# A change to a kernel

A Trainium2 kernel in raw Bass. Each change is traced through the code before it is run; then its result is given, and at the end why.

## The inputs

From the reference program:

~~~python
kernel_name = 'mk_gnn_resnorm_d4_gnn_r64_1dfcb5'
~~~

The reference program's inputs, by name, type and shape:

~~~text
x: float32 [100000, 64]
src: int32 [50000]
dst: int32 [50000]
edge_type_200: int32 [50000]
edge_weight: float32 [50000]
L0_gnn_relation_embed: float32 [200, 64]
L0_gnn_W_h: float32 [64, 256]
L0_gnn_W_t: float32 [64, 256]
L0_gnn_W_r: float32 [64, 256]
L0_gnn_att_h: float32 [4, 64]
L0_gnn_att_t: float32 [4, 64]
L0_gnn_att_r: float32 [4, 64]
L0_gnn_W_o: float32 [256, 64]
L1_gnn_W: float32 [64, 64]
L1_gnn_b: float32 [64]
L1_gnn_gamma: float32 [64]
L1_gnn_beta: float32 [64]
L2_gnn_W: float32 [3, 64, 64]
L2_gnn_bias: float32 [64]
L3_gnn_W_lin: float32 [64, 64]
L3_gnn_b_lin: float32 [64]
L3_gnn_eps: float32 [1]
L3_gnn_W1: float32 [64, 64]
L3_gnn_gamma: float32 [64]
L3_gnn_beta: float32 [64]
L3_gnn_W2: float32 [64, 64]
~~~

## The kernel

This version passes the check below. Parts that the changes do not touch are left out, as marked.

~~~python
from contextlib import ExitStack, contextmanager
import concourse.bass as bass
from concourse import mybir
P = 128
N = 100000
E = 50000
D = 64
H = 4
R = 200
BLK = 256
NBLK = 392
NP = BLK * NBLK
J = NP // P
# ... lines 14 to 28 left out
class Chain:
    def __init__(self, eng, sem, base=0):
        self.eng, self.sem, self.base, self.n = eng, sem, base, 0
    def link(self, ins):
        self.n += 1
        ins.then_inc(self.sem, 1)
        self.eng.wait_ge(self.sem, self.base + self.n)
# ... lines 36 to 58 left out
def wait(eng, sem, value):
    if not (isinstance(value, int) and value <= 0):
        eng.wait_ge(sem, value)
SPENT = []
@contextmanager
def semaphore(nc, name):
    handle = nc.alloc_semaphore(name=name)
    yield handle
    SPENT.append(handle)
def recycle(nc):
    nc.clear_and_free_semaphores(SPENT)
    SPENT.clear()
    nc.all_engine_barrier()
class Tensors:
    pass
def tensors(nc, ctx):
    t = Tensors()
    def sb(name, shape, dt=F32):
        return ctx.enter_context(nc.sbuf_tensor(name, shape, dt))
    def dram(name, shape, dt=F32):
        return nc.dram_tensor(name, shape, dt).ap()
    t.iota = sb("iota", [P, NBLK], F16)
    t.ident = sb("ident", [P, P])
    t.before = sb("before", [P, P], F16)
    t.notbefore = sb("notbefore", [P, P], F16)
    t.beforef = sb("beforef", [P, P])
    t.beforea = sb("beforea", [P, 2, BLK])
    t.ones = sb("ones", [P, P])
    t.base_lo = sb("base_lo", [P, 2, BLK])
    t.base_hi = sb("base_hi", [P, 2, NBLK])
    t.by_lo_s = dram("by_lo_s", [EP, 4])
    t.by_lo_t = dram("by_lo_t", [EP, 2])
    t.sorted_s = dram("sorted_s", [EP, 4])
    t.sorted_t = dram("sorted_t", [EP, 2])
    t.turned = sb("turned", [Q, 2, 4, BLK])
    t.xe = dram("xe", [NP, D + 1])
    t.in_degree = dram("in_degree", [NP, 1])
    return t
def constants(nc, t):
    with ExitStack() as ctx:
        diff = ctx.enter_context(nc.sbuf_tensor("diff", [P, BLK], I32))
        row = ctx.enter_context(nc.sbuf_tensor("row", [P, NBLK], I32))
        made = ctx.enter_context(semaphore(nc, "iotas_made"))
        block = ctx.enter_context(nc.Block())
        @block.gpsimd
        def _(pool):
            nc.gpsimd.iota(diff[:], [[1, BLK]], base=0, channel_multiplier=-1).then_inc(made, 1)
            nc.gpsimd.iota(row[:], [[1, NBLK]], base=0, channel_multiplier=0).then_inc(made, 1)
        @block.vector
        def _(dve):
            dve.wait_ge(made, 2)
            nc.vector.tensor_copy(t.iota[:], row[:])
            nc.vector.memset(t.ones[:], 1.0)
            nc.vector.tensor_scalar(t.ident[:], diff[:, 0:P], 0.0, None, ALU.is_equal)
            nc.vector.tensor_scalar(t.before[:], diff[:, 0:P], 0.0, None, ALU.is_gt)
            nc.vector.tensor_scalar(t.notbefore[:], diff[:, 0:P], 0.0, None, ALU.is_le)
            nc.vector.tensor_scalar(t.beforef[:], diff[:, 0:P], 0.0, None, ALU.is_gt)
            nc.vector.tensor_scalar(t.beforea[:, 0, :], diff[:], 0.0, None, ALU.is_gt)
            nc.vector.tensor_scalar(t.beforea[:, 1, :], diff[:], float(P), None, ALU.is_gt)
def digits(dve, link, key_i, lo, hi, tmp):
    link(dve.tensor_scalar(tmp, key_i, BLK - 1, None, ALU.bitwise_and))
    link(dve.tensor_copy(lo, tmp))
    link(dve.tensor_scalar(tmp, key_i, 8, None, ALU.logical_shift_right))
    link(dve.tensor_copy(hi, tmp))
def histogram(nc, t, x, lo, hi):
    with ExitStack() as ctx:
        def sb(name, shape, dt=F32):
            return ctx.enter_context(nc.sbuf_tensor(name, shape, dt))
        def sem(name):
            return ctx.enter_context(semaphore(nc, name))
        SLOTS = 4
        oh = sb("onehots", [P, SLOTS, 2, BLK + NBLK], F16)
        zeros = sb("hist_zeros", [P, NBLK], F16)
        blank = sb("blank", [P, H * D])
        cnt = sb("counts", [P, 2, 2, NBLK])
        rows = sb("row_sums", [P, 4])
        rowsb = sb("row_sums_b", [P, 4, P])
        incl = sb("inclusive", [P, NBLK])
        node = sb("node_rows", [P, 2, 2, NBLK])
        flag = sb("node_flags", [P, 2, NBLK])
        ps = ctx.enter_context(nc.psum_tensor("hist_ps", [P, 8, 512], F32))
        ready = sem("onehots_ready")
        used = sem("onehots_used")
        zero = sem("hist_zero")
        chain = sem("hist_chain")
# ... lines 144 to 162 stand in the diff
                for u in range(SLOTS):
                    wait(dve, used, i * SLOTS + u + 3 - SLOTS)
                    for k in range(2):
                        nc.vector.tensor_scalar(oh[:, u, k, 0:BLK], t.iota[:, 0:BLK],
                                                lo[:, k, bass.ds(i * SLOTS + u, 1)], None, ALU.is_equal)
                        last = nc.vector.tensor_scalar(oh[:, u, k, BLK:], t.iota[:],
                                                       hi[:, k, bass.ds(i * SLOTS + u, 1)], None, ALU.is_equal)
                    last.then_inc(ready, 1)
            dve.wait_ge(used, TILES + 2)
            c = Chain(dve, chain)
            for k in range(2):
                c.link(nc.vector.tensor_copy(cnt[:, k, :, :], ps[:, 2 * k:2 * k + 2, 0:NBLK]))
                c.link(nc.vector.tensor_reduce(rows[:, 2 * k:2 * k + 2], cnt[:, k, :, :], AX.X, ALU.add))
                for m in range(2):
                    c.link(nc.vector.tensor_scalar(rowsb[:, 2 * k + m, :], t.ones[:],
                                                   rows[:, 2 * k + m:2 * k + m + 1], None, ALU.mult))
            for k in range(2):
                dve.wait_ge(pe, 2 * k + 1)
                c.link(nc.vector.tensor_copy(t.base_lo[:, k, :], ps[:, 4, 0:BLK]))
                c.link(nc.vector.tensor_tensor_scan(incl[:], t.ones[:, 0:1].to_broadcast([P, NBLK]), ps[:, 5, 0:NBLK],
                                                    0.0, ALU.mult, ALU.add))
                c.link(nc.vector.tensor_tensor(t.base_hi[:, k, :], incl[:], ps[:, 5, 0:NBLK], ALU.subtract))
                if k == 0:
                    dve.wait_ge(pe, 2)
                    for m in range(2):
                        c.link(nc.vector.tensor_tensor(node[:, 0, m, :], ps[:, 6 + m, 0:NBLK], t.base_hi[:, 0, :], ALU.add))
                        c.link(nc.vector.tensor_scalar(flag[:, m, :], cnt[:, 0, m, :], 0.0, None, ALU.is_gt))
                        c.link(nc.vector.tensor_tensor(node[:, 0, m, :], node[:, 0, m, :], cnt[:, 0, m, :], ALU.add))
                        c.link(nc.vector.scalar_tensor_tensor(node[:, 0, m, :], node[:, 0, m, :], -1.0 - NONE,
                                                              flag[:, m, :], ALU.add, ALU.mult))
                        c.link(nc.vector.tensor_scalar(node[:, 0, m, :], node[:, 0, m, :], NONE, None, ALU.add))
            for k in range(2):
                for g in range(4):
                    dve.wait_ge(pe, 3 + 4 * k + g + 1)
                    c.link(nc.vector.tensor_copy(t.turned[:, k, g, :], ps[0:Q, 4 + g, 0:BLK]))
        @block.tensor
        def _(pe_):
            pe_.wait_ge(zero, 1)
            for k in range(2):
                for m in range(2):
                    ins = nc.tensor.matmul(ps[:, 2 * k + m, 0:NBLK], zeros[:, 0:P], zeros[:],
                                           start=True, stop=False, skip_group_check=True)
                ins.then_inc(used, 1)
            @repeat(pe_, TILES // SLOTS)
            def _(i):
                for u in range(SLOTS):
                    pe_.wait_ge(ready, i * SLOTS + u + 1)
                    for k in range(2):
                        for m in range(2):
                            ins = nc.tensor.matmul(ps[:, 2 * k + m, 0:NBLK], oh[:, u, k, m * P:(m + 1) * P],
                                                   oh[:, u, k, BLK:], start=False, stop=False, skip_group_check=True)
                    ins.then_inc(used, 1)
            for k in range(2):
                pe_.wait_ge(chain, [8, 11][k])
                for m in range(2):
                    nc.tensor.matmul(ps[:, 4, 0:BLK], rowsb[:, 2 * k + m, :], t.beforea[:, m, :], start=m == 0, stop=m == 1)
                for m in range(2):
                    ins = nc.tensor.matmul(ps[:, 5, 0:NBLK], t.ones[:], cnt[:, k, m, :], start=m == 0, stop=m == 1)
                ins.then_inc(pe, 1)
                if k == 0:
                    nc.tensor.matmul(ps[:, 6, 0:NBLK], t.beforef[:], cnt[:, 0, 0, :], start=True, stop=True)
                    nc.tensor.matmul(ps[:, 7, 0:NBLK], t.ones[:], cnt[:, 0, 0, :], start=True, stop=False)
                    nc.tensor.matmul(ps[:, 7, 0:NBLK], t.beforef[:], cnt[:, 0, 1, :], start=False, stop=True).then_inc(pe, 1)
            for k in range(2):
                for g in range(4):
                    pe_.wait_ge(chain, 24 if k == 0 else 24 + g + 1)
                    for m in range(2):
                        src = node[:, 0, m, :] if k == 0 else cnt[:, 1, m, :]
                        ins = nc.tensor.transpose(ps[0:Q, 4 + g, m * P:(m + 1) * P],
                                                  src[:, g * Q:(g + 1) * Q], t.ident[:])
# ... lines 233 to 238 stand in the diff
def radix_pass(nc, t, name, pay, dig, width, base, dst, ends=False):
    W = [4, 2]
    with ExitStack() as ctx:
        def sb(n, shape, dt=F32):
            return ctx.enter_context(nc.sbuf_tensor(f"{name}_{n}", shape, dt))
        def sem(n):
            return ctx.enter_context(semaphore(nc, f"{name}_{n}"))
        oh = sb("onehot", [P, 2, 2, width], F16)
        junk = sb("junk", [P, 2, 2, width])
        pos = sb("pos", [P, 2, 2, CT])
        pos_i = sb("pos_i", [P, 2, 2, CT], I32)
        stage = [sb(f"stage{k}", [P, 2, CT, W[k]]) for k in range(2)]
        acc = ctx.enter_context(nc.psum_tensor(f"{name}_acc", [P, 2, 512], F32))
        ready, counted, freed, picked = ([sem(f"{n}{k}") for k in range(2)] for n in
                                         ("onehot_ready", "counted", "onehot_free", "picked"))
        posok = sem("positions_ready")
        staged, passed = sem("staged"), sem("passed")
        sent = [sem("sent0"), sem("sent1")]
        copied = sem("copied")
        block = ctx.enter_context(nc.Block())
        B = 2 * CT
        @block.sync
        def _(sp):
            if ends:
                at = t.xe.rearrange("(g q a) w -> q g a w", g=4, q=Q)
                for g in range(4):
                    sp.dma_start(at[:, g, :, D:D + 1], t.turned[:, 0, g, :].unsqueeze(2), allow_slow_non_contiguous=True).then_inc(copied, 16)
                sp.wait_ge(copied, 64)
        @block.vector
        def _(dve):
            def onehot(i, n, k):
                wait(dve, freed[k], i * B + n)
                nc.vector.tensor_scalar(oh[:, n % 2, k, :], t.iota[:, 0:width], dig[:, k, bass.ds(i * B + n, 1)], None,
                                        ALU.is_equal).then_inc(ready[k], 1)
            @repeat(dve, PAIRS)
            def _(i):
                for k in range(2):
                    onehot(i, 0, k)
                for u in range(2):
                    wait(dve, sent[u], i * 16 * 2 * CT)
                    for c in range(CT):
                        n = u * CT + c
                        for k in range(2):
                            if n + 1 < B:
                                onehot(i, n + 1, k)
                            dve.wait_ge(counted[k], i * B + n + 1)
                            nc.vector.tensor_tensor_reduce(junk[:, n % 2, k, :], oh[:, n % 2, k, :], acc[:, k, 0:width],
                                                           1.0, 0.0, ALU.mult, ALU.add,
                                                           pos[:, u, k, c:c + 1]).then_inc(picked[k], 1)
                    for k in range(2):
                        dve.wait_ge(picked[k], i * B + (u + 1) * CT)
                    nc.vector.tensor_copy(pos_i[:, u, :, :], pos[:, u, :, :]).then_inc(posok, 1)
        @block.tensor
        def _(pe):
            for k in range(2):
                nc.tensor.matmul(acc[:, k, 0:width], t.ident[:], base[:, k, :], start=True, stop=False,
                                 skip_group_check=True).then_inc(freed[k], 1)
            @repeat(pe, PAIRS)
            def _(i):
                for n in range(B):
                    for k in range(2):
                        if n > 0 or not isinstance(i, int):
                            pe.wait_ge(picked[k], i * B + n)
                            nc.tensor.matmul(acc[:, k, 0:width], t.notbefore[:], oh[:, (n - 1) % 2, k, :],
                                             start=False, stop=False, skip_group_check=True).then_inc(freed[k], 1)
                        pe.wait_ge(ready[k], i * B + n + 1)
                        nc.tensor.matmul(acc[:, k, 0:width], t.before[:], oh[:, n % 2, k, :],
                                         start=False, stop=False, skip_group_check=True).then_inc(counted[k], 1)
        @block.scalar
        def _(act):
            @repeat(act, PAIRS)
            def _(i):
                for u in range(2):
                    wait(act, sent[u], i * 16 * 2 * CT)
                    for k in range(2):
                        ins = nc.scalar.copy(stage[k][:, u, :, :], pay[k][:, bass.ds(i * B + u * CT, CT), 0:W[k]])
                    ins.then_inc(staged, 1)
        @block.gpsimd
        def _(pool):
            @repeat(pool, PAIRS)
# ... lines 319 to 330 left out
def sort_edges(nc, t, x, src, dst, etype, weight):
    with ExitStack() as ctx:
        def sb(name, shape, dt=F32):
            return ctx.enter_context(nc.sbuf_tensor(name, shape, dt))
# ... lines 335 to 341 left out
        with ExitStack() as c2:
            loaded = c2.enter_context(semaphore(nc, "edges_loaded"))
            chain = c2.enter_context(semaphore(nc, "digit_chain"))
# ... lines 345 to 363 left out
        with ExitStack() as c2:
            loaded = c2.enter_context(semaphore(nc, "by_lo_loaded"))
            chain = c2.enter_context(semaphore(nc, "digit2_chain"))
# ... lines 367 to 380 left out
def add_tensors(nc, ctx, t):
    def sb(name, shape, dt=F32):
        return ctx.enter_context(nc.sbuf_tensor(name, shape, dt))
# ... lines 384 to 411 left out
    t.sum0 = dram("sum0", [NP + 512, D + 1])
    t.sum_s = dram("sum_s", [NP + 512, D])
    t.sum_t = dram("sum_t", [NP + 512, D])
    t.cheb_msg = dram("cheb_msg", [TILES // CT, P, CT * D])
    t.cheb_rows = dram("cheb_rows", [EP + P, D])
def segment_scan(nc, t, name, factor, adds, outs, reverse, biggest=False):
# ... lines 418 to 423 left out
    with ExitStack() as ctx:
# ... lines 425 to 429 left out
        chain = ctx.enter_context(semaphore(nc, f"{name}_chain"))
# ... lines 431 to 461 left out
def to_tiles(nc, t, name, rows, outs):
    F = len(rows)
    with ExitStack() as ctx:
        flat = ctx.enter_context(nc.sbuf_tensor(f"{name}_flat", [Q, F, 4, P], F32))
        ps = ctx.enter_context(nc.psum_tensor(f"{name}_ps", [P, 2, 512], F32))
        loaded = ctx.enter_context(semaphore(nc, f"{name}_loaded"))
# ... lines 468 to 471 left out
        def _(sp):
            for f in range(F):
                sp.dma_start(flat[:, f], rows[f].rearrange("(c q p) -> q c p", c=4, q=Q)).then_inc(loaded, 16)
# ... lines 475 to 488 left out
def edge_fields(nc, t):
    with ExitStack() as ctx:
        def sb(name, shape, dt=F32):
            return ctx.enter_context(nc.sbuf_tensor(name, shape, dt))
# ... lines 493 to 507 left out
        with ExitStack() as c2:
            ps = c2.enter_context(nc.psum_tensor("field_ps", [P, 3, 512], F32))
            loaded = c2.enter_context(semaphore(nc, "rows_loaded"))
            ends = c2.enter_context(semaphore(nc, "key_ends_set"))
            chain = c2.enter_context(semaphore(nc, "field_chain"))
# ... lines 513 to 524 left out
            def _(sp):
# ... lines 526 to 528 left out
                for k in range(2):
                    rows = sums[k].rearrange("(p j) w -> p j w", p=P)
                    sp.dma_start(keys[1:P, k, 0:1], rows[0:P - 1, TILES - 1, 0:1], allow_slow_non_contiguous=True).then_inc(loaded, 16)
                    sp.dma_start(keys[0:P - 1, k, TILES + 1:TILES + 2], rows[1:P, 0, 0:1], allow_slow_non_contiguous=True).then_inc(loaded, 16)
# ... lines 533 to 546 left out
            def _(dve):
# ... lines 548 to 578 left out
                for k, (span, node) in enumerate(((t.span_s, t.fix_node_s), (t.span_t, t.fix_node_t))):
# ... lines 580 to 595 left out
                    c.link(nc.vector.scalar_tensor_tensor(d, row[:], float(NP), first, ALU.add, ALU.subtract))
# ... lines 597 to 602 left out
    with ExitStack() as ctx:
        tmp = ctx.enter_context(nc.sbuf_tensor("dinv_tmp", [P, 2, TILES], F32))
        chain = ctx.enter_context(semaphore(nc, "dinv_chain"))
# ... lines 606 to 631 left out
def weights(nc, ctx, t, w):
    def sb(name, shape, dt=F32):
        return ctx.enter_context(nc.sbuf_tensor(name, shape, dt))
# ... lines 635 to 648 left out
    t.rows = sb("rows", [1, 4, 2 * D])
# ... lines 650 to 653 left out
    with ExitStack() as c2:
        def tmp(name, shape):
            return c2.enter_context(nc.sbuf_tensor(name, shape, F32))
        def sem(name):
            return c2.enter_context(semaphore(nc, name))
# ... lines 659 to 667 left out
        cleared, loaded, chain, pe_done, act_done = sem("w_cleared"), sem("w_loaded"), sem("w_chain"), sem("w_pe"), sem("w_act")
# ... lines 669 to 676 left out
        for h in (0, 1):
            half = slice(h * D, (h + 1) * D)
# ... lines 679 to 690 left out
        def _(sp):
            sp.wait_ge(cleared, 1)
# ... lines 693 to 695 left out
        def _(dve):
            for a in (t.dense0, t.dense1, t.dense2, t.dense3, t.out3, t.center2, t.rows):
                nc.vector.memset(a[:], 0.0)
            nc.vector.memset(t.att[:], 0.0).then_inc(cleared, 1)
            dve.wait_ge(cleared, 1)
# ... lines 701 to 717 left out
            up, down = slice(0, D), slice(D, P)
# ... lines 719 to 727 left out
            for m in range(2):
                centred([(t.wo_c[:, m, :], wo[:, m, :], slice(0, P))], wo[:, m, :])
            centred([(t.cheb_c[:], t.cheb_c[:], slice(0, P))], t.cheb_c[:])
            for n in range(2):
                for h in (0, 1):
                    centred([(t.rows[0:1, n, h * D:(h + 1) * D], brow[0:1, n, h * D:(h + 1) * D], slice(0, 1))],
                            brow[0:1, n, h * D:(h + 1) * D], 1)
            c.link(nc.vector.tensor_copy(t.rows[0:1, 2, :], brow[0:1, 2, :]))
# ... lines 736 to 762 left out
def edge_scores(nc, t, x):
    with ExitStack() as ctx:
        def sb(name, shape, dt=F32):
            return ctx.enter_context(nc.sbuf_tensor("sc_" + name, shape, dt))
        def sem(name):
            return ctx.enter_context(semaphore(nc, "sc_" + name))
        def sems(name):
            return [sem(name + str(u)) for u in range(2)]
# ... lines 771 to 787 left out
        leaky_ready, stored, kept, passed = sems("leaky_ready"), sems("stored"), sems("kept"), sem("passed")
        ids, sp_passed = sem("ids"), sem("sp_passed")
        followed, blank_made, cleared = sem("followed"), sem("blank_made"), sem("cleared")
# ... lines 791 to 793 left out
        def _(pool):
            nc.gpsimd.iota(relid_i[:], [[R // 2, 2]], base=0, channel_multiplier=1).then_inc(ids, 1)
            @repeat(pool, PAIRS)
            def _(i):
                for u in range(2):
# ... lines 799 to 803 left out
                    for c in range(CT):
                        for g, (rows, cols) in enumerate(((x, slice(0, D)), (t.xe, slice(D, 2 * D + 1)))):
                            pool.indirect_dma_start(out=got[:, u, c, cols], out_offset=None, in_=rows,
# ... lines 807 to 830 left out
        def _(act):
            act.wait_ge(blank_made, 1)
            clears = 0
            for tab in (t.sum0, t.sum_s, t.sum_t):
                flat = tab.rearrange("(p r) w -> p (r w)", p=P)
                for a in range(0, flat.shape[1], blank.shape[1]):
                    b = min(flat.shape[1], a + blank.shape[1])
                    act.dma_start(flat[:, a:b], blank[:, 0:b - a]).then_inc(cleared, 16)
                    clears += 1
            def indices(u, at):
                nc.scalar.copy(idx[:, u, 0, :], t.s_col[:, at])
                nc.scalar.copy(idx[:, u, 1, :], t.t_col[:, at]).then_inc(idx_ready[u], 1)
            for u in range(2):
                indices(u, slice(u * CT, (u + 1) * CT))
            @skewed(act, PAIRS, 1)
            def _(ago):
# ... lines 847 to 849 left out
                for i, u in ago(1):
# ... lines 851 to 859 left out
                    for b, (lo, hi) in enumerate(parts):
                        ins = nc.scalar.copy(raw[:, u, lo:hi], pss[0:H, b, 0:hi - lo])
                    ins.then_inc(raw_ready[u], 1)
            act.wait_ge(cleared, 16 * clears)
# ... lines 864 to 889 left out
        def _(pe):
            @skewed(pe, PAIRS, 1)
            def _(ago):
# ... lines 893 to 899 left out
                for i, u in ago(1):
                    pe.wait_ge(xt_ready[u], i + 1)
                    def project(q):
                        g, m, z = q // 2, q % 2, q % 2
                        half = slice(g * D, (g + 1) * D)
# ... lines 905 to 932 left out
def edge_softmax(nc, t):
    with ExitStack() as ctx:
        def sb(name, shape, dt=F32):
            return ctx.enter_context(nc.sbuf_tensor("sm_" + name, shape, dt))
# ... lines 937 to 974 left out
        with ExitStack() as c2:
            chain = c2.enter_context(semaphore(nc, "sm_chain"))
# ... lines 977 to 983 left out
def edge_pass(nc, t, name, kind, runs, span, fix, table=None, idx=None, put=None, target=None):
    heads = kind in ("heads", "heads_out")
    W = H * D if heads else D
    G = table.shape[1] if table is not None else 0
# ... lines 988 to 995 left out
    banks = kind == "heads" and table is not None
    with ExitStack() as ctx:
        def sb(n, shape, dt=F32):
            return ctx.enter_context(nc.sbuf_tensor(f"{name}_{n}", shape, dt))
        def sem(n):
            return ctx.enter_context(semaphore(nc, f"{name}_{n}"))
        def sems(n):
            return [sem(n + str(u)) for u in range(2)]
# ... lines 1004 to 1012 left out
        if table is not None:
            gidx = sb("gather_idx", [P, 2, CT], I32)
            got = sb("got", [P, 2, CT, G])
        if heads and table is not None:
# ... lines 1017 to 1034 left out
        linked, blank, added = sem("linked"), sem("blank"), sem("added")
        runs_ready, side_scaled, zeroed = sems("runs_ready"), sems("side_scaled"), sems("zeroed")
        rt_done, rt_read, gt_done, gt_read, lin_done = sem("rt_done"), sem("rt_read"), sem("gt_done"), sem("gt_read"), sem("lin_done")
        into_summed, into_ready, into_added = sem("into_summed"), sem("into_ready"), sem("into_added")
        pool_passed, sp_passed, pe_passed, setup = sem("pool_passed"), sem("sp_passed"), sem("pe_passed"), sem("setup")
# ... lines 1040 to 1050 left out
        def _(pool):
            def gather(i, u):
# ... lines 1053 to 1062 left out
                for c in range(CT):
                    at = bass.IndirectOffsetOnAxis(gidx[:, u, c:c + 1], 0)
                    if heads:
                        pool.indirect_dma_start(out=got[:, u, c, :], out_offset=None, in_=table, in_offset=at,
                                                bounds_check=EP - 1, oob_is_err=False).then_inc(gathered[u], 16)
                    else:
                        pool.indirect_dma_start(out=got[:, u, c, :], out_offset=None, in_=table, in_offset=at
                                                ).then_inc(gathered[u], 16)
            def scatter(i, u):
# ... lines 1072 to 1074 left out
                for c in range(CT):
                    pool.indirect_dma_start(out=target, out_offset=bass.IndirectOffsetOnAxis(pidx[:, u, c:c + 1], 0),
                                            in_=out[:, u, c, :], in_offset=None, bounds_check=NP - 1,
                                            oob_is_err=False).then_inc(stored[u], 16)
            if table is not None:
# ... lines 1080 to 1111 left out
        def _(dve):
# ... lines 1113 to 1116 left out
            if heads and table is not None:
# ... lines 1118 to 1121 left out
            def _(ago):
                for i, u in ago(0):
                    at = bass.ds((i * 2 + u) * CT, CT)
                    if table is not None:
# ... lines 1126 to 1128 left out
                    if heads:
# ... lines 1130 to 1132 left out
                        if table is None:
# ... lines 1134 to 1210 left out
        def _(act):
            if kind == "gin":
                act.dma_start(lin[D:D + 1, :], t.b_lin).then_inc(setup, 16)
            if table is not None:
                if heads:
                    act.wait_ge(blank, 1)
                for u in range(2):
                    nc.scalar.copy(gidx[:, u], idx[:, u * CT:(u + 1) * CT]).then_inc(idx_ready[u], 1)
                    if heads:
                        nc.scalar.copy(got[:, u], zeros[:]).then_inc(zeroed[u], 1)
            @repeat(act, PAIRS)
            def _(i):
                for u in range(2):
                    at = bass.ds((i * 2 + u) * CT, CT)
                    wait(act, *msg_used(i, u))
                    nc.scalar.copy(runs_now[:, u], runs[:, at]).then_inc(runs_ready[u], 1)
# ... lines 1227 to 1231 left out
                    if table is not None:
                        act.wait_ge(gathered[u], (i + 1) * 16 * CT)
                        nc.scalar.copy(gidx[:, u], idx[:, bass.ds((i * 2 + 2 + u) * CT, CT)]).then_inc(idx_ready[u], 1)
                        if heads:
                            act.wait_ge(added, i * 2 + u + 1)
                            nc.scalar.copy(got[:, u], zeros[:]).then_inc(zeroed[u], 1)
                    if nodes:
                        wait(act, stored[u], i * 16 * CT)
                        nc.scalar.copy(pidx[:, u], put[:, at]).then_inc(put_ready[u], 1)
# ... lines 1241 to 1249 left out
                    if turned:
                        act.wait_ge(rt_done, i * 2 + u + 1)
                        wait(act, product[1 - u], i + u)
                        for m in range(C):
                            for b, (lo, hi) in enumerate(parts):
                                ins = nc.scalar.copy(rt[:, m, lo:hi], ps_rt[:, m, b, 0:hi - lo])
# ... lines 1256 to 1299 left out
def attention(nc, t):
# ... lines 1301 to 1303 left out
    for k in range(1, 4):
        recycle(nc)
        a, b = tables[(k - 1) % 2], tables[k % 2]
        edge_pass(nc, t, f"hop{k}", "heads", t.runs_s, t.span_s, t.fix_edge, table=a, idx=t.next_col, target=b)
    recycle(nc)
    edge_pass(nc, t, "hop4", "heads_out", t.runs_s, t.span_s, t.fix_node_s, table=tables[1], idx=t.next_col, put=t.put_s, target=t.sum0)
T = 14
TD = T * D
STEPS = J // (2 * T)
EPS = 1e-5
def chunk(table, i, u, width=D):
    return table[0:NP, :].rearrange("(p j) w -> p j w", p=P)[:, bass.ds((i * 2 + u) * T, T), 0:width]
# ... lines 1316 to 1319 left out
def dense_pass(nc, t, name, kind, src, add, weight, outs, bias=None, x1=None):
    gathered_in = kind in ("round", "join")
    with ExitStack() as ctx:
        def sb(n, shape, dt=F32):
            return ctx.enter_context(nc.sbuf_tensor(f"{name}_{n}", shape, dt))
# ... lines 1325 to 1428 left out
        def _(dve):
            if bias is not None:
                c = Chain(dve, bias_chain)
                if kind == "join":
                    f = Chain(dve, folded)
                    f.link(nc.vector.memset(gw[:], 0.0))
                    halves = [(slice(h * D, (h + 1) * D), slice(h * D, (h + 1) * D)) for h in range(2)]
                    blocks = [(gw[p, q], weight[p, q], t.gamma1[p], gmean[p, 0:1]) for p, q in halves]
                    blocks += [(grow[:, q], t.rows[0:1, bias, q], t.gamma1[0:1], gmean[0:1, 2 + n:3 + n])
# ... lines 1438 to 1530 left out
        def _(pe):
            if bias is not None:
                ins = nc.tensor.matmul(ps_t[0:3, 0, 0:P], t.ones[0:1, 0:3], t.rows[0:1, bias, :], start=True, stop=True)
# ... lines 1534 to 1573 left out
        def _(act):
            @skewed(act, STEPS, JOIN if kind == "join" else NORM)
            def _(ago):
# ... lines 1577 to 1583 left out
                for i, u in ago(TURN):
                    act.wait_ge(turned[u], i + 1)
                    wait(act, (g_product if kind == "join" else product)[u], i)
                    nc.scalar.copy(gt[:, u], ps_t[:, u % banks, 0:TD]).then_inc(gt_ready[u], 1)
# ... lines 1588 to 1601 left out
def node_degrees(nc, t, ctx, part):
    with ExitStack() as c2:
        n = f"deg{part}_"
        tmp = c2.enter_context(nc.sbuf_tensor(n + "tmp", [P, 2, J], F32))
        loaded = c2.enter_context(semaphore(nc, n + "loaded"))
        chain = c2.enter_context(semaphore(nc, n + "chain"))
        root = c2.enter_context(semaphore(nc, n + "root"))
        block = c2.enter_context(nc.Block())
        if part == 0:
            index = c2.enter_context(nc.sbuf_tensor(n + "index", [P, J], I32))
            @block.gpsimd
            def _(pool):
                nc.gpsimd.iota(index[:], [[1, J]], base=0, channel_multiplier=J).then_inc(root, 1)
# ... lines 1615 to 1638 left out
def gin_first(nc, t, x3, add, z1t):
    with ExitStack() as ctx:
        def sb(n, shape, dt=F32):
            return ctx.enter_context(nc.sbuf_tensor(f"bn_{n}", shape, dt))
        def sem(n):
            return ctx.enter_context(semaphore(nc, f"bn_{n}"))
        def sems(n):
            return [sem(n + str(u)) for u in range(2)]
# ... lines 1647 to 1653 left out
        z_ready, squared, stored, sp_passed, chain, folded, root = sems("z_ready"), sems("squared"), sems("stored"), sem("sp_passed"), sem("chain"), sem("folded"), sem("root")
# ... lines 1655 to 1665 left out
        def _(dve):
# ... lines 1667 to 1675 left out
            for h in range(2):
                half = slice(h * D, (h + 1) * D)
# ... lines 1678 to 1709 left out
        def _(act):
            @repeat(act, STEPS)
            def _(i):
                for u in range(2):
                    act.wait_ge(turned[u], i + 1)
                    wait(act, product[u], i)
                    nc.scalar.copy(gt[:, u], ps_t[:, u, 0:TD]).then_inc(gt_ready[u], 1)
# ... lines 1717 to 1729 left out
def gin_last(nc, t, x3, z1t, out):
    with ExitStack() as ctx:
        def sb(n, shape, dt=F32):
            return ctx.enter_context(nc.sbuf_tensor(f"last_{n}", shape, dt))
        def sem(n):
            return ctx.enter_context(semaphore(nc, f"last_{n}"))
        def sems(n):
            return [sem(n + str(u)) for u in range(2)]
# ... lines 1738 to 1742 left out
        inv_ready, y_ready, stored, sp_passed = sems("inv_ready"), sems("y_ready"), sems("stored"), sem("sp_passed")
# ... lines 1744 to 1807 left out
def node_tensors(nc, ctx, t):
    def sb(name, shape, dt=F32):
        return ctx.enter_context(nc.sbuf_tensor(name, shape, dt))
    def dram(name, shape, dt=F32):
        return nc.dram_tensor(name, shape, dt).ap()
    t.dis = sb("dis", [P, J])
    t.deg = sb("deg", [P, J])
    t.dinv = sb("dinv", [P, J])
    t.real = sb("real", [P, J])
    t.bn = sb("bn", [P, 2])
    t.x1 = dram("x1", [NP, D])
    t.xt = dram("xt", [NP, D])
    t.x2 = dram("x2", [NP, D])
    t.xs = dram("xs", [NP, D])
    t.x3 = dram("x3", [NP, D])
    t.z1t = dram("z1t", [2 * STEPS, P, TD])
def four_layers(nc, w, out):
    SPENT.clear()
    with ExitStack() as ctx:
# ... lines 1827 to 1840 left out
        for k in range(4):
            recycle(nc)
            edge_pass(nc, t, f"gcn{k}", "plain", t.runs_t, t.span_t, t.fix_node_t, table=t.xt, idx=t.t_row_s, put=t.put_t, target=t.sum_t)
# ... lines 1844 to 1848 left out
        edge_pass(nc, t, "cheb1", "cheb1", t.runs_s, t.span_s, t.fix_edge, table=t.xs, idx=t.t_col, target=t.cheb_rows)
        recycle(nc)
        edge_pass(nc, t, "cheb2", "cheb2", t.runs_s, t.span_s, t.fix_node_s, table=t.cheb_rows, idx=t.next_col, put=t.put_s, target=t.sum_s)
# ... lines 1852 to 1854 left out
        edge_pass(nc, t, "gin", "gin", t.runs_s, t.span_s, t.fix_node_s, table=t.x3, idx=t.t_col, put=t.put_s, target=t.sum_s)
# ... lines 1856 to 1858 left out
def kernel(**inputs):
# ... lines 1860 to 1867 left out
    x = np.zeros((NP, D), a["x"].dtype)
# ... lines 1869 to 1881 left out
    out = nc.dram_tensor("out", [NP, D], F32, kind="ExternalOutput").ap()
# ... lines 1883 to 1885 left out
~~~

## The check

Each version is built for the chip and then run in the instruction-level simulator with its race detector on. The run must end, and the outputs must be finite and agree with the reference within bounds. A version can fail by a data race, a semaphore race, a deadlock, NaN or inf, wrong values, a read of memory that it has not written, or a refusal by the build. The simulator fills memory that was never written with NaN and refuses most reads of bytes that still belong to an earlier tile.

## Change 1, to the kernel above

~~~diff
--- before.py
+++ after.py
@@ -144,19 +144,32 @@
         pe = sem("hist_pe")
         stored = sem("hist_stored")
         blank_made, cleared = sem("blank_made"), sem("tables_cleared")
+        XC = 16
+        narrow, wide = sb("x_narrow", [P, 2, J // XC, D]), sb("x_wide", [P, 2, J // XC, D + 1])
+        x_in, x_out = ([sem(f"{n}{u}") for u in range(2)] for n in ("x_in", "x_out"))
+        x_wide = sem("x_wide")
+        def part(table, m):
+            return table.rearrange("(p j) w -> p j w", p=P)[:, m * (J // XC):(m + 1) * (J // XC), :]
         block = ctx.enter_context(nc.Block())
         @block.scalar
         def _(act):
-            for m in range(8):
-                rows = slice(m * NP // 8, (m + 1) * NP // 8)
-                act.dma_start(t.xe[rows, 0:D], x[rows, :]).then_inc(cleared, 16)
             act.wait_ge(blank_made, 1)
             for tab in (t.edges_a, t.edges_b, t.cheb_rows):
                 act.dma_start(tab[EP:EP + P, :], blank[:, 0:tab.shape[1]]).then_inc(cleared, 16)
-            act.wait_ge(cleared, 16 * 11)
+            for m in range(XC):
+                act.wait_ge(x_in[m % 2], 16 * (m // 2 + 1))
+                if m >= 2:
+                    act.wait_ge(x_out[m % 2], 16 * (m // 2))
+                nc.scalar.copy(wide[:, m % 2, :, 0:D], narrow[:, m % 2]).then_inc(x_wide, 1)
+                act.wait_ge(x_wide, m + 1)
+                act.dma_start(part(t.xe, m), wide[:, m % 2]).then_inc(x_out[m % 2], 16)
+            for u in range(2):
+                act.wait_ge(x_out[u], 16 * XC // 2)
+            act.wait_ge(cleared, 48)
         @block.vector
         def _(dve):
             nc.vector.memset(zeros[:], 0.0).then_inc(zero, 1)
+            nc.vector.memset(wide[:, :, :, D:], 0.0)
             nc.vector.memset(blank[:], 0.0).then_inc(blank_made, 1)
             @repeat(dve, TILES // SLOTS)
             def _(i):
@@ -233,6 +246,10 @@
                     ins.then_inc(pe, 1)
         @block.sync
         def _(sp):
+            for m in range(XC):
+                if m >= 2:
+                    sp.wait_ge(x_wide, m - 1)
+                sp.dma_start(narrow[:, m % 2], part(x, m)).then_inc(x_in[m % 2], 16)
             sp.wait_ge(chain, 32)
             sp.dma_start(t.in_degree.rearrange("(g q a) o -> q g (a o)", g=4, q=Q), t.turned[:, 1, :, :]).then_inc(stored, 16)
             sp.wait_ge(stored, 16)
~~~

### Trace

**Step 1. The diff in order.**
- Hunk 1a: adds SBUF tensors `x_narrow` [128, 2, 49, 64] and `x_wide` [128, 2, 49, 65], semaphores `x_in0/1`, `x_out0/1`, `x_wide`, and the helper `part`.
- Hunk 1b, scalar: removes eight DRAM-to-DRAM copies `t.xe[rows, 0:D] <- x[rows, :]`. Adds 16 trips that copy `narrow` to `wide` and store `wide` to `t.xe`. The final `cleared` wait falls from 176 to 48.
- Hunk 1c, vector: adds a memset of `wide[:, :, :, D:]` in front of the `blank` memset.
- Hunk 2, sync: adds 16 loads of `x` into `narrow` ahead of `sp.wait_ge(chain, 32)`.

**Step 2. Shapes and coverage.** NP = 256·392 = 100352, J = 784 and J // 16 = 49 exactly, so 16·49 = 784 leaves no remainder. `part(x, m)` is [128, 49, 64], matching `narrow[:, m % 2]`. `part(t.xe, m)` is [128, 49, 65], matching `wide[:, m % 2]`. Both sides use the same "(p j) w" split with p = 128, so row p·784 + j of `x` lands at the same row of `t.xe`. Trip 0 covers j 0..48, trip 7 covers 343..391, and trip 15 covers 735..783. All rows are covered once. `x` has NP rows from `np.zeros((NP, D), ...)`, so the tail is in bounds.

**Step 3. Space and descriptors.** The growth per partition is 2·49·64·4 = 25088 B plus 2·49·65·4 = 25480 B, or 50568 B. The printed histogram tensors add 10368 (`oh`), 784, 1024, 6272, 16, 2048, 1568, 6272 and 3136, about 31.5 KB. The printed `tensors` list adds about 18 KB. `lo`, `hi` and the payload are allocated in left-out lines, so a complete total cannot be formed, but about 100 KB printed stands against roughly 208 KB usable. Each load moves one 12544 B run per partition, nowhere near the 65,535-descriptor limit the Trainium skill gives for HWDGE.

**Step 4. Can a load overwrite `narrow` before its copy has read it?** SP issues m = 0 and 1 freely. For m = 2 it waits `x_wide >= 1`, posted by copy 0, the last reader of slot 0. For m = 8 it waits 7, posted by copy 6. For m = 15 it waits 14, posted by copy 13, the last reader of slot 1. Only ACT copies increment `x_wide`, in order. The line `sp.wait_ge(x_wide, m - 1)` settles it.

**Step 5. Does `x_in` mean the right load?** Copy m waits `x_in[m % 2] >= 16 * (m // 2 + 1)`: 16 for m = 0, 80 for m = 8, 128 for m = 15. The skill's DMA page warns that two DMAs in flight on one semaphore can fill a count early. Load m + 2 on the same semaphore is issued only after copy m has completed, and copy m had waited for load m in full. There is one load in flight per semaphore, so partial counts cannot mix.

**Step 6. `wide` reuse and its store.** Copy m, for m ≥ 2, waits `x_out[m % 2] >= 16 * (m // 2)`. For m = 2 that is 16, the store of trip 0; for m = 8 it is 64, the fourth even store (trip 6); for m = 15 it is 112, the seventh odd store (trip 13). Before each store, `act.wait_ge(x_wide, m + 1)` waits for the copy itself, so a DMA issued from the same queue does not run ahead of the ACT write. Again one store is in flight per semaphore.

**Step 7. Who writes column D of `wide`?** The copies write only 0:D, while the store reads 0:65. Column 64 of both slots comes from the DVE memset, which carries no increment of its own. Is it complete when ACT stores? The next DVE instruction, `memset(blank)`, posts `blank_made`, and ACT waits for it before anything else. VectorE is strict FIFO by the skill, and by its VectorE page an instruction does not start until the previous one has drained, unless it is not held. The partition starts here are both 0 and the memsets have no inputs, so overlap is not excluded by that text alone. FIFO retirement still lets the later increment stand for the earlier write, as the four one-hot writes under one `last.then_inc(ready, 1)` require. In addition, the memset covers 98 elements and `blank` covers 256 afterwards.

**Step 8. Column D of `t.xe` is now stored as 0 here.** `radix_pass` with `ends` writes that column from `t.turned`, in another Block. Could the store land later and erase it? ACT ends with `act.wait_ge(x_out[u], 16 * XC // 2)`, that is 128 for each u, eight stores of 16. All stores have landed before ACT leaves this block, and `t.turned` itself is produced by this histogram. The call order inside `sort_edges` is left out; the data dependence puts `ends` afterwards.

**Step 9. The removed copies and the `cleared` count.** The eight removed DMAs took 8·16 of 176 with them. The three blank stores remain, 3·16 = 48, equal to the new wait. The ordering of `t.xe` for later blocks is now carried by the `x_out` waits.

**Step 10. Deadlock.** ACT needs `blank_made`, which DVE posts with no wait before it. SP needs copies, copies need loads 0 and 1, and those need nothing. At m = 2, SP waits for copy 0, which needs only load 0. The last SP trip needs copy 13, which needs the store of trip 11. SP then reaches `chain` 32, which depends on DVE and PE only. The cycle is open.

**Step 11. Legality and names.** ScalarE copies fp32 SBUF to SBUF with three-dimension patterns; the memset is [128, 2, 49, 1]; partitions come from dim 0. The DMAs do not cast, as the removed HWDGE copy from `x` to `t.xe` also did not. The name "x_wide" labels both a tensor and a semaphore. They come from different allocators (`nc.sbuf_tensor` and `nc.alloc_semaphore`); the Trainium skill does not say whether names may coincide, and no printed line shows a refusal. Five more semaphores join those later freed by `recycle`; the running count sits in left-out lines.

**Step 12. Weighing.** No certain fault was found. The riskiest new access is the store that reads column D of `wide`, ordered by `act.wait_ge(blank_made, 1)` behind the later DVE memset; the slot rotation is closed by the `x_in`, `x_wide` and `x_out` waits. Residual risk lies in the shared name and unseen totals. The forecast is that the version passes.

Verdict before the run: it passes the check (chance of passing: 88 in 100).

### Result

The version passed the check. It also gave the right result on a Trainium2 chip.

## Why change 1 passed

A near version failed with a semaphore race:

~~~text
SemaphoreRace: Activation (I-131) waits for semaphore $111 x_in >= 16, which can be met by SP (I-505) (incremented it to 16) and also by SP (I-506) (incremented it to 32): on hardware the wait may pass after either.
~~~

From that version to this one:

~~~diff
--- before.py
+++ after.py
@@ -147,5 +147,6 @@
         XC = 16
         narrow, wide = sb("x_narrow", [P, 2, J // XC, D]), sb("x_wide", [P, 2, J // XC, D + 1])
-        x_in, x_wide, x_out = sem("x_in"), sem("x_wide"), sem("x_out")
+        x_in, x_out = ([sem(f"{n}{u}") for u in range(2)] for n in ("x_in", "x_out"))
+        x_wide = sem("x_wide")
         def part(table, m):
             return table.rearrange("(p j) w -> p j w", p=P)[:, m * (J // XC):(m + 1) * (J // XC), :]
@@ -157,11 +158,12 @@
                 act.dma_start(tab[EP:EP + P, :], blank[:, 0:tab.shape[1]]).then_inc(cleared, 16)
             for m in range(XC):
-                act.wait_ge(x_in, 16 * (m + 1))
+                act.wait_ge(x_in[m % 2], 16 * (m // 2 + 1))
                 if m >= 2:
-                    act.wait_ge(x_out, 16 * (m - 1))
+                    act.wait_ge(x_out[m % 2], 16 * (m // 2))
                 nc.scalar.copy(wide[:, m % 2, :, 0:D], narrow[:, m % 2]).then_inc(x_wide, 1)
                 act.wait_ge(x_wide, m + 1)
-                act.dma_start(part(t.xe, m), wide[:, m % 2]).then_inc(x_out, 16)
-            act.wait_ge(x_out, 16 * XC)
+                act.dma_start(part(t.xe, m), wide[:, m % 2]).then_inc(x_out[m % 2], 16)
+            for u in range(2):
+                act.wait_ge(x_out[u], 16 * XC // 2)
             act.wait_ge(cleared, 48)
         @block.vector
@@ -248,5 +250,5 @@
                 if m >= 2:
                     sp.wait_ge(x_wide, m - 1)
-                sp.dma_start(narrow[:, m % 2], part(x, m)).then_inc(x_in, 16)
+                sp.dma_start(narrow[:, m % 2], part(x, m)).then_inc(x_in[m % 2], 16)
             sp.wait_ge(chain, 32)
             sp.dma_start(t.in_degree.rearrange("(g q a) o -> q g (a o)", g=4, q=Q), t.turned[:, 1, :, :]).then_inc(stored, 16)
~~~

The riskiest place is the start of the copy loop. SP issues loads 0 and 1 with no wait between them, so two loads are in flight together. The passing version gives each parity its own semaphore: `.then_inc(x_in[m % 2], 16)`, met by `act.wait_ge(x_in[m % 2], 16 * (m // 2 + 1))`. Load m + 2 on one semaphore follows `sp.wait_ge(x_wide, m - 1)`, which for that load waits for `m + 1` and so needs copy m, and copy m waited for load m in full. So each semaphore has one load in flight.

In the near version both loads increment one `x_in`. The message names Activation's wait `x_in >= 16`, met by SP I-505 (to 16) or I-506 (to 32); as the first two increments of `x_in`, these are loads 0 and 1. Copy 0 could then pass on increments of load 1 while `narrow[:, 0]` is incomplete.

The rule, one semaphore per in-flight slot, comes from the Trainium skill's DMA page, which reports stale data measured on trn2; the message reports a race of that kind. No chip run of the near version is shown.

The single `x_out` there had the same shape: `16 * (m - 1)` was waited for while stores m - 2 and m - 1 could both be in flight. The message does not name it; the split by parity closes it too.

The trace in hindsight. The forecast was right. Step 5 decided it, by showing one load in flight per `x_in` semaphore; step 6 did the same for `x_out`. The recounted values hold: 50568 B of growth, waits 16, 80 and 128 on `x_in`, 16, 64 and 112 on `x_out`, and the final 128 and 48.

The result settles three open doubts for this build and its check: the name "x_wide" shared by a tensor and a semaphore, the space total, and the semaphore count. Step 8's call order and step 3's total rested on left-out lines. Step 7's "FIFO retirement" was partly an inference from queue order; the right result on the chip agrees with it without proving it on every schedule.

To carry over. When a copy is rebuilt as a double-buffered DMA pipeline, count how many DMAs can be in flight on each semaphore at every wait. If two can be, and nothing orders the second's increments after the first's or after the wait, the wait for the first is unsafe; give each slot its own semaphore and check that a slot's next DMA is issued only after its previous completion has been waited for.
